# A change to a kernel

A Trainium2 kernel in raw Bass. Each change is traced through the code before it is run; then its result is given, and at the end why.

## The inputs

From the reference program:

~~~python
kernel_name = 'mk_macaron_d1_jaxref_r8_90a7e0'
_drawn_inputs = setup_inputs
def setup_inputs(seed: int=0):
    np.random.seed(seed)
    _w = jnp.asarray
    def _L0_attn_setup():
        import jax, jax.numpy as jnp
        import numpy as np
        N_HEAD = 16
        EPS = 1e-05
        ROPE_BASE = 10000.0
        key = jax.random.key(seed)
        ks = jax.random.split(key, 6)
        B, T, C = (2, 256, 128)
        s = 0.02
        return {'x': jax.random.normal(ks[0], (B, T, C), dtype=jnp.float32), 'wq': jax.random.normal(ks[1], (C, C), dtype=jnp.float32) * s, 'wk': jax.random.normal(ks[2], (C, C), dtype=jnp.float32) * s, 'wv': jax.random.normal(ks[3], (C, C), dtype=jnp.float32) * s, 'wproj': jax.random.normal(ks[4], (C, C), dtype=jnp.float32) * s, 'g_rms': jnp.ones((C // N_HEAD,), dtype=jnp.float32)}
    _L0_attn_in = _L0_attn_setup()
    def _L0_ffn_setup():
        import jax, jax.numpy as jnp
        import numpy as np
        D_MODEL, D_FF, N_EXP = (128, 512, 8)
        key = jax.random.key(seed)
        ks = jax.random.split(key, 8)
        s = lambda fan_in: 1.0 / np.sqrt(fan_in)
        x = jax.random.normal(ks[0], (4, 256, D_MODEL), dtype=jnp.float32)
        Wr = jax.random.uniform(ks[1], (N_EXP, D_MODEL), jnp.float32, -s(D_MODEL), s(D_MODEL))
        br = jax.random.uniform(ks[2], (N_EXP,), jnp.float32, -s(D_MODEL), s(D_MODEL))
        W1 = jax.random.uniform(ks[3], (N_EXP, D_FF, D_MODEL), jnp.float32, -s(D_MODEL), s(D_MODEL))
        b1 = jax.random.uniform(ks[4], (N_EXP, D_FF), jnp.float32, -s(D_MODEL), s(D_MODEL))
        W2 = jax.random.uniform(ks[5], (N_EXP, D_MODEL, D_FF), jnp.float32, -s(D_FF), s(D_FF))
        b2 = jax.random.uniform(ks[6], (N_EXP, D_MODEL), jnp.float32, -s(D_FF), s(D_FF))
        return {'x': x, 'Wr': Wr, 'br': br, 'W1': W1, 'b1': b1, 'W2': W2, 'b2': b2}
    _L0_ffn_in = _L0_ffn_setup()
    _d = {'L0_attn_x': _L0_attn_in['x'], 'L0_attn_wq': _L0_attn_in['wq'], 'L0_attn_wk': _L0_attn_in['wk'], 'L0_attn_wv': _L0_attn_in['wv'], 'L0_attn_wproj': _L0_attn_in['wproj'], 'L0_attn_g_rms': _L0_attn_in['g_rms'], 'L0_ffn_Wr': _L0_ffn_in['Wr'], 'L0_ffn_br': _L0_ffn_in['br'], 'L0_ffn_W1': _L0_ffn_in['W1'], 'L0_ffn_b1': _L0_ffn_in['b1'], 'L0_ffn_W2': _L0_ffn_in['W2'], 'L0_ffn_b2': _L0_ffn_in['b2']}
    _x0 = _d['L0_attn_x']
    _d['L0_attn_x'] = jax.random.normal(jax.random.fold_in(jax.random.key(seed), 1), (16, 256, 128), dtype=_x0.dtype)
    del _x0
    return _d
def setup_inputs(seed=0):
    import zlib
    import numpy as np
    out = dict(_drawn_inputs(seed))
    spreads = {'L0_attn_g_rms': (1.0, 0.6)}
    factors = {'L0_attn_wq': 6.196, 'L0_attn_wk': 8.0, 'L0_attn_wv': 5.443, 'L0_attn_wproj': 5.307}
    for name, (base, spread) in spreads.items():
        noise = np.random.default_rng([zlib.crc32(name.encode()), seed]).standard_normal(out[name].shape)
        drawn = base * np.exp(spread * noise) if base else spread * noise
        out[name] = jnp.asarray(drawn.astype(out[name].dtype))
    for name, factor in factors.items():
        out[name] = (out[name] * factor).astype(out[name].dtype)
    return out
~~~

## The kernel

This version passes the check below. Parts that the changes do not touch are left out, as marked.

~~~python
import concourse.bass as bass
from concourse import mybir
from contextlib import ExitStack
import numpy as np
P = 128
SEQ_TILES = 2
N_SEQ = 16
N_TILES = N_SEQ * SEQ_TILES
T = SEQ_TILES * P
N_HEAD = 16
HD = P // N_HEAD
N_EXP = 8
D_FF = 512
FC = D_FF // P
EPS = 1e-5
S_TILES = N_TILES + N_EXP - 1
CH = 4
N_CHUNK = N_TILES // CH
GH = 4
N_GRP = N_HEAD // GH
R_XS = 7
R_WS = 3
R_YS = 4
LEAD = 5
SPLIT = 3 * HD
R_QK = 8
R_V = 5
MAX_LEAD = 6
QKT_LEAD = 7
FIRST = -20
N_LOT = 1 + N_CHUNK
ROW = P + 3
CAP = N_TILES * P + P
ROUTE_LOTS = ((0, 24), (24, 28), (28, 32))
NORM_AT = {60: 1}
INVERSE_AT = {53: 0, 61: 1}
LOGITS_AT = {61: 1}
HOT_AT = {55: 0, 61: 1}
SEEN_AT = {56: 0, 61: 1}
RANK_AT = {57: 0, 62: 1}
PLACE_AT = {58: 0, 62: 1}
TABLE_AT = 59
FULL = ROUTE_LOTS[0][1] - N_EXP + 1
TAIL = 64
SENT_LOT = 1
SPARE = N_TILES - ROUTE_LOTS[SENT_LOT][1] + 1
AHEAD = 7
DRAIN_FIRST = {0: (64,), 1: (65,)}
DRAIN_SECOND = {2: (66, 67), 3: (68,)}
LAST = {"norm": 4, "inverse": 5, "logits": 5, "hot": 5, "seen": 6, "rank": 8, "place": 7, "ends": 8, "table": 9}
XN4_LATE = -2
HIGH_AT = {-12: 0, -5: 1}
GATHER_STEP = [-14, -14, -10, -10, -9, -5, -3, -1, -6, -3, -2, 1, 2, 5, 6, 9, 10, 13, 14, 17, 18, 21, 22, 25]
def program(nc, x, wqkvT, wpT, g_rms, wrT, br, w1T, b1, w2T, b2,
            ident, before, ones, expert_rank, tile_start, rope_cos, rope_sin, out):
    F32, F32R, I32, BF16 = mybir.dt.float32, mybir.dt.float32r, mybir.dt.int32, mybir.dt.bfloat16
    ALU, ACT, AX = mybir.AluOpType, mybir.ActivationFunctionType, mybir.AxisListType.X
    ds = bass.ds
    rows = nc.dram_tensor("rows", [N_TILES * P, P + 2], F32).ap()
    slots = nc.dram_tensor("slots", [N_EXP * CAP + P, ROW], F32).ap()
    mid = nc.dram_tensor("mid", [S_TILES * P, P], F32).ap()
    x_tiles = x.rearrange("(j p) d -> p j d", p=P)
    row_tiles = rows.rearrange("(j p) d -> p j d", p=P)
    ctx = ExitStack()
    with ctx:
        def sb(name, shape, dt=F32):
            return ctx.enter_context(nc.sbuf_tensor(name, shape, dt))
        def pb(name, shape=(P, 512), dt=F32):
            return ctx.enter_context(nc.psum_tensor(name, list(shape), dt))
        def sem(name):
            return ctx.enter_context(nc.semaphore(name))
        XX = sb("XX", [P, N_TILES, ROW])
        X, Rstd, NegMr, Id = XX[:, :, 0:P], XX[:, :, P], XX[:, :, P + 1], XX[:, :, P + 2].bitcast(I32)
        XN = sb("XN", [P, 2 * SEQ_TILES, P])
# ... lines 75 to 86 left out
        I = sb("I", [P, P])
# ... lines 88 to 124 left out
        Done = sb("Done", [P, N_EXP + 1])
        Run = sb("Run", [P, len(ROUTE_LOTS), N_EXP])
        Place = sb("Place", [P, N_TILES, N_EXP])
        Mod = sb("Mod", [P, N_TILES], I32)
# ... lines 129 to 153 left out
        XT = Sq[:].rearrange("p u q t d -> p u (q t d)")
# ... lines 155 to 160 left out
        HL = sb("HL", [P, 2, 2, SEQ_TILES, N_HEAD, 4, HD], F32R)
# ... lines 162 to 168 left out
        PS = pb("PS", [P, 8, 512])
# ... lines 170 to 175 left out
        step_done = sem("step_done")
# ... lines 177 to 194 left out
        sent_ready = sem("sent_ready")
        lot_out = [sem(f"lot_out{i}") for i in range(len(ROUTE_LOTS))]
        lot_ready = sem("lot_ready")
        lg_terms = sem("lg_terms")
# ... lines 199 to 234 left out
        filled7 = sem("filled7")
        emptied7 = sem("emptied7")
# ... lines 237 to 253 left out
        N_ALL = N_SEQ * N_GRP
        N_CONST = 15
        END = N_ALL + 5
        LOT = [None, slice(0, 2), slice(2, CH)] + [slice(CH * c, CH * c + CH) for c in range(1, N_CHUNK)]
        LN = [slice(0, N_TILES)] + LOT[1:] + [slice(a, b) for a, b in ROUTE_LOTS]
        STATS_AT = {(-15, -4, 1)[c - 1] if c < 4 else 8 * c - 26: c + 2 for c in range(1, N_CHUNK)}
        ROOT_AT = {(-14, -3, 2)[c - 1] if c < 4 else 8 * c - 23: c + 2 for c in range(1, N_CHUNK)}
        POOL_LOTS = 6
        EARLY = 8
        GATHER_AT = {}
        for j in range(EARLY, N_TILES):
            GATHER_AT.setdefault(GATHER_STEP[j - EARLY], []).append(j)
        FILL = {-18: 40, -16: 1, -14: 4, -13: 0, -12: 3, -10: 4, -9: 3, -8: 3, -7: 4, -6: 3, -5: 2, -4: 2, -3: 1, -2: 2, -1: 1}
        def lot(j):
            return 1 if j < 2 else 2 + j // CH if j >= CH else 2
        HIGH, LOW = ((0, slice(0, 3, 2)), (1, slice(0, 2))), ((0, 1), (1, 2))
        def group(m):
            return 0 <= m < N_ALL
        def seq(n, lead):
            b, r = divmod(n + lead, N_GRP)
            return b if r == 0 and 0 <= b < N_SEQ else -1
        def score_bank(m, pair):
            return 4 if pair else 0 if m % 2 and group(m + MAX_LEAD) else 2
        def max_bank(m, pair):
            return 2 * ((m + pair) % 2)
        use6, use7 = {}, {}
        for n in range(FIRST, END):
            for what, lead in (("yb", -5), ("nmaxT", 2), ("proj", -8)):
                if seq(n, lead) >= 0:
                    use7[what, seq(n, lead)] = len(use7) + 1
            if seq(n, -7) >= 0 or seq(n, 17) >= 0:
                use7["turn", n] = len(use7) + 1
            if group(n - 1) and n % 2 == 0:
                use6["yu", n // 2 - 1] = len(use6) + 1
# ... lines 288 to 295 left out
        def xt_bank(n):
            return n % 2 if n < S_TILES else 0
        def y_bank(n):
            return 6 + n % 2 if n < S_TILES else 1
        def tile_expert(k, t):
            return (Exp2I if k and t >= FULL else ExpI)[0:1, t:t + 1]
        def count(first, n, u):
            return len([t for t in range(first, n + 1) if t % R_YS == u])
        @block.sync
        def _(sp):
# ... lines 306 to 332 left out
            for b in range(N_SEQ):
                sp.wait_ge(emptied7, use7["nmaxT", b])
                for g in range(N_GRP):
                    sp.dma_start(QkT[SPLIT:P:32, (N_GRP * b + g) % R_QK, 0, :].bitcast(F32),
                                 NmaxT[g:P:32, b % 2, :].bitcast(F32)).then_inc(max_in[(N_GRP * b + g) % R_QK], 16)
            def fetch_tile(t):
                n = S_TILES + t
                if t >= R_XS:
                    sp.wait_ge(y_out[(n - R_XS) % R_YS], 16 * count(S_TILES, n - R_XS, (n - R_XS) % R_YS))
                first = sp.value_load(OffI[0:1, t:t + 1], min_val=0, max_val=N_EXP * CAP)
                sp.dma_start(Xs[:, t % R_XS, :], slots[ds(first, P), :]).then_inc(x2_in[t % R_XS], 16)
            sp.wait_ge(offs_ready, 1)
            sp.wait_ge(lot_out[0], 16 * ROUTE_LOTS[0][1])
            for t in range(AHEAD):
                fetch_tile(t)
# ... lines 348 to 355 left out
            for i in range(1, len(ROUTE_LOTS)):
                sp.wait_ge(lot_out[i], 16 * (ROUTE_LOTS[i][1] - ROUTE_LOTS[i][0]))
            for t in range(FULL, S_TILES):
                fetch_tile(t)
# ... lines 360 to 362 left out
        def _(pool):
# ... lines 364 to 382 left out
                def gather(t):
                    u = t % R_XS
                    if t >= R_XS:
                        pool.wait_ge(y_ready, t - R_XS + 1)
                    pool.indirect_dma_start(
                        Xs[:, u, 0:P + 2], None, rows,
                        bass.IndirectOffsetOnAxis(ap=TokI[:, t:t + 1], axis=0),
                        bounds_check=N_TILES * P - 1, oob_is_err=False).then_inc(xs_in[u], 16)
# ... lines 391 to 395 left out
            def place(i, j):
                if j == ROUTE_LOTS[i][0]:
                    pool.wait_ge(lot_ready, i + 1)
                    if i == SENT_LOT + 1:
                        pool.wait_ge(sent_out, 16 * (N_EXP + 1))
                pool.indirect_dma_start(
                    slots, bass.IndirectOffsetOnAxis(ap=SlotI[:, j:j + 1], axis=0),
                    XX[:, j, :], None,
                    bounds_check=N_EXP * CAP - 1, oob_is_err=False).then_inc(lot_out[i], 16)
            def scatter(t):
                n = S_TILES + t
                pool.wait_ge(y_ready, n + 1)
                pool.indirect_dma_start(
                    out, bass.IndirectOffsetOnAxis(ap=Xs[:, t % R_XS, P + 2:P + 3].bitcast(I32), axis=0),
                    Ys[:, n % R_YS, :], None,
                    bounds_check=N_TILES * P - 1, oob_is_err=False).then_inc(y_out[n % R_YS], 16)
            def fetch(j):
                pool.indirect_dma_start(
                    X[:, j, :], None, mid,
                    bass.IndirectOffsetOnAxis(ap=SlotI[:, j:j + 1], axis=0),
                    bounds_check=S_TILES * P - 1, oob_is_err=False).then_inc(mid_in[lot(j)], 16)
# ... lines 417 to 466 left out
            def split(b):
# ... lines 468 to 470 left out
                if b >= 2:
                    pool.wait_ge(filled7, use7["qkT", N_GRP * (b - 2) + N_GRP - 1])
                n = SEQ_TILES * N_HEAD
                if b >= len(HIGH_AT):
# ... lines 475 to 497 left out
            lot_layernorm(N_LOT + 1)
            r = slice(*ROUTE_LOTS[0])
            shape = [P, r.stop - r.start, N_EXP]
            pool.wait_ge(ln_rstd, N_LOT + 2)
            nc.gpsimd.tensor_tensor(NegMr[:, r], Mean[:, r], Rstd[:, r], ALU.mult).then_inc(lg_terms, 1)
            pool.wait_ge(emptied7, use7["proj", r.stop // SEQ_TILES - 1])
            nc.gpsimd.tensor_tensor(Lg[:, r], Lg[:, r], Rstd[:, r].unsqueeze(2).to_broadcast(shape), ALU.mult).then_inc(lg_terms, 1)
            pool.wait_ge(lg_terms, 2)
            nc.gpsimd.tensor_scalar(NegMr[:, r], NegMr[:, r], -1.0, None, ALU.mult).then_inc(ln_shift, 1)
            nc.gpsimd.tensor_tensor(Lg[:, r], Lg[:, r], Br[:].unsqueeze(1).to_broadcast(shape), ALU.add).then_inc(lg_ready, 1)
            for i in range(2):
                for j in range(*ROUTE_LOTS[i]):
                    place(i, j)
            last = list(range(*ROUTE_LOTS[2]))
            for t in range(S_TILES):
                if t >= LAST["place"] and last:
# ... lines 514 to 516 left out
        def _(pe):
            def turn_chunk(c, bank):
                for u in range(CH):
                    last = nc.tensor.transpose(PS[:, bank, u * P:(u + 1) * P], X[:, CH * c + u, :], I[:])
                last.then_inc(xnT_ps, 1)
            def logits(c, bank):
                pe.wait_ge(xnT_ready, c + 1)
                for u in range(CH):
                    j = CH * c + u
                    last = nc.tensor.matmul(PS[:, bank, j * N_EXP:(j + 1) * N_EXP],
                                            XT[:, c % 2, u * P:(u + 1) * P], WrC,
                                            start=True, stop=True)
                last.then_inc(logits_ps, 1)
            def totals():
                pe.wait_ge(totals_ready, 1)
                tot = Seen[:, N_TILES - 1, :]
                nc.tensor.matmul(PS[:, 3, 0:N_EXP], Before[:], tot, start=True, stop=True)
                nc.tensor.matmul(PS[:, 3, N_EXP:2 * N_EXP], Ones[:], tot, start=True, stop=True).then_inc(counts_ps, 1)
            def rank(i):
                pe.wait_ge(emptied7, use7["rank", i] - 1)
                pe.wait_ge(totals_ready, i + 2)
                if i:
                    nc.tensor.matmul(PS[:, 7, 0:N_EXP], Ones[:], Run[:, i - 1, :], start=True, stop=False)
                last = nc.tensor.matmul(PS[:, 7, 0:N_EXP], Before[:], Seen[:, ROUTE_LOTS[i][1] - 1, :], start=(i == 0), stop=True)
                last = nc.tensor.matmul(PS[:, 7, N_EXP:2 * N_EXP], Ones[:], Run[:, i, :], start=True, stop=True)
                last.then_inc(filled7, 1)
            def invert():
                pe.wait_ge(ids_ready, 2)
                for j in range(N_TILES):
                    if j % (N_TILES // 2) == 0:
                        pe.wait_ge(at_col, 2 * j // N_TILES + 1)
                    last = nc.tensor.matmul(PS[:, 3, 0:2 * S_TILES], AtCol[:, j, :],
                                            Ids[:, j, :, :].rearrange("p a t -> p (a t)"),
                                            start=(j == 0), stop=(j == N_TILES - 1))
                last.then_inc(tok_ps, 1)
            def experts(k):
                K0 = k * S_TILES
                def x_transpose(t):
                    n = K0 + t
                    pe.wait_ge(xr_ready, n + 1)
                    if n >= (1 if k else 2):
                        pe.wait_ge(xsT_ready, n if k else n - 1)
                    nc.tensor.transpose(PS[:, xt_bank(n), 0:P], Xr[:, n % 2, :], I[:]).then_inc(xsT_ps, 1)
                def up(t):
                    n = K0 + t
                    pe.wait_ge(xsT_ready, n + 1)
                    pe.wait_ge(ws_ready, n + 1)
                    if n >= 2:
                        pe.wait_ge(hA_ready, n - 1)
                        pe.wait_ge(hB_ready, n - 1)
                    for c in range(FC):
                        last = nc.tensor.matmul(PS[:, 2 + 2 * (n % 2) + c // 2, (c % 2) * P:(c % 2 + 1) * P],
                                                Ws[:, n % R_WS, c * P:(c + 1) * P], XsT[:, n % 2, :],
                                                start=True, stop=True)
                    last.then_inc(h_ps, 1)
                def down(t):
                    n = K0 + t
                    e = pe.value_load(tile_expert(k, t), min_val=0, max_val=N_EXP - 1)
                    pe.wait_ge(hA_ready, n + 1)
                    pe.wait_ge(hB_ready, n + 1)
                    if n >= (1 if k else 2):
                        pe.wait_ge(y_ready, n if k else n - 1)
                    for c in range(FC):
                        last = nc.tensor.matmul(PS[:, y_bank(n), 0:P], HsT[:, n % 2, c, :],
                                                W2[:, ds(e * D_FF + c * P, P)], start=(c == 0), stop=(c == FC - 1))
                    last.then_inc(y_ps, 1)
                pe.wait_ge(slots_ready, k + 1)
                x_transpose(0)
                for t in range(S_TILES + 1):
                    if k:
                        for n in DRAIN_FIRST.get(t, ()):
                            step(n)
                        if t == LAST["rank"]:
                            rank(len(ROUTE_LOTS) - 1)
                        if t == FULL:
                            pe.wait_ge(slots_ready, 3)
                    if t < S_TILES:
                        up(t)
                    if k:
                        for n in DRAIN_SECOND.get(t, ()):
                            step(n)
                    if t + 1 < S_TILES:
# ... lines 599 to 601 left out
            def fill_const(count):
                for _ in range(count):
                    nc.tensor.matmul(PS[:, 7, :], Col[:], Col[:].unsqueeze(1).to_broadcast([P, 4, P]), start=True, stop=True)
# ... lines 605 to 628 left out
            def project_qkv(b, tt):
                if tt == 0:
                    pe.wait_ge(emptied7, use7["turn", N_GRP * b - 17])
                if use6[f"qkv{tt}", b] > 1:
                    pe.wait_ge(emptied6, use6[f"qkv{tt}", b] - 1)
                nc.tensor.matmul(PS[:, 6, 0:3 * P + N_EXP], XnT[:, b % 2, tt * P:(tt + 1) * P], Wqkv[:],
                                 start=True, stop=True).then_inc(filled6, 1)
            def qk_transpose(m):
# ... lines 637 to 639 left out
                if g == 0:
                    pe.wait_ge(hl_ready, b + 1)
                before7 = [k for k, v in use7.items() if v == use7["qkT", m] - 1]
                if before7 and before7[0][0] != "qkT":
                    pe.wait_ge(emptied7, use7["qkT", m] - 1)
                for qk in range(2):
                    for tt in range(SEQ_TILES):
# ... lines 647 to 649 left out
            def max_scores(m, pair):
                if pair == 0:
                    pe.wait_ge(emptied7, use7["qkT", m])
                if pair == 0 and m:
                    pe.wait_ge(smax_ready, 2 * m)
                if pair == 1 and group(m - MAX_LEAD):
                    pe.wait_ge(exp_ready, 2 * (m - MAX_LEAD) + 1)
                elif pair == 1 and m:
                    pe.wait_ge(smax_ready, 2 * m - 1)
                for tt in range(SEQ_TILES):
                    for h in (2 * pair, 2 * pair + 1):
                        rows = slice(32 * h, 32 * h + SPLIT)
                        last = nc.tensor.matmul(PS[:, max_bank(m, pair) + h % 2, tt * T:(tt + 1) * T],
                                                QkT[rows, m % R_QK, 0, tt * P:(tt + 1) * P],
                                                QkT[rows, m % R_QK, 1, :], start=True, stop=True)
                last.then_inc(smax_ps, 1)
            def max_transpose(b):
                pe.wait_ge(smax_ready, 2 * N_GRP * (b + 1))
                if not group(N_GRP * b - 2 + MAX_LEAD):
                    pe.wait_ge(emptied7, use7["nmaxT", b] - 1)
                for tt in range(SEQ_TILES):
                    last = nc.tensor.transpose(PS[:, 7, tt * P:(tt + 1) * P], Smax[:, b % 2, tt, :], I[:])
                last.then_inc(filled7, 1)
            def scores(m):
                b, g = divmod(m, N_GRP)
                pe.wait_ge(max_in[m % R_QK], 16 * (m // R_QK + 1))
                pe.wait_ge(smax_ready, min(2 * (m + MAX_LEAD - 1) + 1, 2 * N_ALL))
                if m:
                    pe.wait_ge(exp_ready, 2 * m)
                for c in range(SEQ_TILES):
                    for h in range(GH):
                        rows = slice(32 * h, 32 * h + SPLIT + 1)
                        last = nc.tensor.matmul(PS[:, score_bank(m, h // 2) + h % 2, c * T:(c + 1) * T],
                                                QkT[rows, m % R_QK, 1, c * P:(c + 1) * P],
                                                QkT[rows, m % R_QK, 0, :], start=True, stop=True)
                last.then_inc(score_ps, 1)
# ... lines 686 to 699 left out
            def y_transpose(b):
                pe.wait_ge(emptied6, use6["yu", 2 * b + 1])
                for tt in range(SEQ_TILES):
                    for p in range(2):
                        at = (2 * tt + p) * P
                        last = nc.tensor.transpose(PS[:, 7, at:at + P], YuT[:, (2 * b + p) % N_GRP, tt * P:(tt + 1) * P], I[:])
                last.then_inc(filled7, 1)
            def turn(n):
                b, c = seq(n, -7), seq(n, 17)
                if b >= 0:
                    pe.wait_ge(emptied7, use7["yb", b])
                    for tt in range(SEQ_TILES):
                        last = nc.tensor.transpose(PS[:, 7, tt * P:(tt + 1) * P], Yn[:, tt, :], I[:])
                if c >= 0:
                    pe.wait_ge(xn_seq, c + 1)
                    for tt in range(SEQ_TILES):
                        last = nc.tensor.transpose(PS[:, 7, T + tt * P:T + (tt + 1) * P], XN[:, SEQ_TILES * (c % 2) + tt, :], I[:])
                last.then_inc(filled7, 1)
            def project(b):
                pe.wait_ge(emptied7, use7["turn", N_GRP * b + 7])
                if b == 0:
                    pe.wait_ge(wpr_ready, 1)
                for tt in range(SEQ_TILES):
                    last = nc.tensor.matmul(PS[:, 7, tt * (P + N_EXP):(tt + 1) * (P + N_EXP)], YnT[:, tt * P:(tt + 1) * P], Wp[:],
                                            start=True, stop=True)
                last.then_inc(filled7, 1)
            def fill(n):
                for _ in range(FILL.get(n, 0)):
                    nc.tensor.matmul(PS[:, 5, :], AtCol[:, 0, :], AtCol[:, 0:4, :].rearrange("p j d -> p (j d)"),
                                     start=True, stop=True)
            pe.wait_ge(wp_in, 16 * N_HEAD)
            pe.wait_ge(xsT_ready, S_TILES)
            nc.tensor.transpose(PS[:, 1, 0:P], Wp[:, 0:P], I[:]).then_inc(wpT_ps, 1)
            pe.wait_ge(wpT_ready, 1)
            nc.tensor.matmul(PS[:, 1, P:P + N_EXP], WpT[:], WrC, start=True, stop=True).then_inc(wpr_ps, 1)
            def step(n):
                fill(n)
                if group(n):
                    scores(n)
                if group(n + MAX_LEAD):
                    max_scores(n + MAX_LEAD, 0)
                else:
                    for key in (("yb", seq(n, -5)), ("proj", seq(n, -8)), ("turn", n)):
                        if use7.get(key, 0) > 1:
                            pe.wait_ge(emptied7, use7[key] - 1)
                if seq(n, -5) >= 0:
                    y_transpose(seq(n, -5))
                if seq(n, 2) >= 0:
                    max_transpose(seq(n, 2))
                if seq(n, -8) >= 0:
                    project(seq(n, -8))
                if ("turn", n) in use7:
                    turn(n)
                if group(n - 1):
                    values(n - 1)
                if group(n + QKT_LEAD) and not group(n - 1):
                    qk_transpose(n + QKT_LEAD)
                if group(n + MAX_LEAD):
                    max_scores(n + MAX_LEAD, 1)
                if group(n + QKT_LEAD) and group(n - 1):
                    qk_transpose(n + QKT_LEAD)
                if seq(n, 16) >= 0:
                    project_qkv(seq(n, 16), 0)
                if seq(n, 14) >= 0:
                    project_qkv(seq(n, 14), 1)
                if n in RANK_AT:
                    rank(RANK_AT[n])
            for n in range(FIRST, TAIL):
                step(n)
            experts(1)
        @block.scalar
        def _(act):
            def copy(dst, src):
                return nc.scalar.activation(dst, src, ACT.Copy)
            def inverse_deviation(i):
                r = LN[i]
                act.wait_ge(ln_var, i + 1)
                nc.scalar.activation(LnVar[:, r], Var[:, r], ACT.Ln).then_inc(ln_log, 1)
                act.wait_ge(ln_log, i + 1)
                nc.scalar.activation(Rstd[:, r], LnVar[:, r], ACT.Exp, scale=-0.5).then_inc(ln_rstd, 1)
                if 1 <= i <= N_LOT:
                    nc.scalar.activation(Std[:, r], LnVar[:, r], ACT.Exp, scale=0.5).then_inc(std_ready, 1)
            def chunk_copy(c, bank):
                act.wait_ge(xnT_ps, c + 1)
                if c >= 2:
                    act.wait_ge(logits_ps, c - 1)
                copy(XT[:, c % 2, :], PS[:, bank, :]).then_inc(xnT_ready, 1)
            def ids():
                act.wait_ge(at_tile, 1)
                act.wait_ge(const_done, N_CONST)
                nc.scalar.activation(Ids[:, :, 1, :], AtTile[:], ACT.Copy, scale=Row[:, 0:1]).then_inc(ids_ready, 1)
            def experts(k):
                K0 = k * S_TILES
                def x_evacuate(t):
                    n = K0 + t
                    act.wait_ge(xsT_ps, n + 1)
                    if n >= 2:
                        act.wait_ge(h_ps, n - 1)
                    copy(XsT[:, n % 2, :], PS[:, xt_bank(n), 0:P]).then_inc(xsT_ready, 1)
                def relu(t):
                    n = K0 + t
                    act.wait_ge(h_ps, n + 1)
                    act.wait_ge(bs_ready, n + 1)
                    if n >= 2:
                        act.wait_ge(y_ps, n - 1)
                    for c in range(2):
                        last = nc.scalar.activation(HsT[:, n % 2, c, :], PS[:, 2 + 2 * (n % 2), c * P:(c + 1) * P],
                                                    ACT.Relu, bias=Bs[:, n % 2, c:c + 1])
                    last.then_inc(hA_ready, 1)
                def w_copy(t):
                    n = K0 + t
                    e = act.value_load(tile_expert(k, t), min_val=0, max_val=N_EXP - 1)
                    if n >= R_WS:
                        act.wait_ge(h_ps, n - R_WS + 1)
                    copy(Ws[:, n % R_WS, :], W1[:, ds(e * D_FF, D_FF)]).then_inc(ws_ready, 1)
                def begin():
                    act.wait_ge(slots_ready, k + 1)
                    act.wait_ge(w_in, 16 * 8)
                    for t in range(R_WS):
                        w_copy(t)
                def run():
                    x_evacuate(0)
                    for t in range(S_TILES):
                        if k:
                            for n in DRAIN_FIRST.get(t, ()):
                                step(n)
                            if t == LAST["inverse"]:
                                inverse_deviation(N_LOT + len(ROUTE_LOTS))
                        relu(t)
                        if t + 1 < S_TILES:
# ... lines 830 to 834 left out
                        if k:
                            for n in DRAIN_SECOND.get(t, ()):
                                step(n)
                return begin, run
# ... lines 839 to 853 left out
            def exps(m, pair):
                if pair == 0:
                    act.wait_ge(score_ps, m + 1)
                nc.scalar.activation(Pt[:, m % 2, 2 * pair:2 * pair + 2, :, :].rearrange("p h c t -> p (h c t)"),
                                     PS[:, score_bank(m, pair):score_bank(m, pair) + 2, :].rearrange("p h t -> p (h t)"),
                                     ACT.Exp, bias=1.0).then_inc(exp_ready, 1)
            def yu_copy(j):
                b = j // 2
                act.wait_ge(filled6, use6["yu", j])
                if b >= 2:
                    act.wait_ge(filled7, use7["yb", b - 2])
                copy(YuT[:, j % N_GRP, :], PS[:, 6, 0:T]).then_inc(emptied6, 1)
            def max_copy(b):
                act.wait_ge(filled7, use7["nmaxT", b])
                if b >= 2:
                    act.wait_ge(score_ps, N_GRP * (b - 1))
                nc.scalar.activation(NmaxT[:, b % 2, :], PS[:, 7, 0:T], ACT.Copy, bias=-1.0, scale=-1.0).then_inc(emptied7, 1)
            def turn_copy(n):
                b, c = seq(n, -7), seq(n, 17)
                act.wait_ge(filled7, use7["turn", n])
                if b >= 0:
                    last = copy(YnT[:], PS[:, 7, 0:T])
                if c >= 0:
                    if c >= 2:
                        act.wait_ge(filled6, use6["qkv1", c - 2])
                    last = copy(XnT[:, c % 2, 0:T], PS[:, 7, T:2 * T])
                last.then_inc(emptied7, 1)
# ... lines 881 to 893 left out
            def qkT_copy(m):
                act.wait_ge(filled7, use7["qkT", m])
                if m >= R_QK:
                    act.wait_ge(score_ps, m - R_QK + 1)
                copy(QkT[:, m % R_QK].rearrange("p q t -> p (q t)"), PS[:, 7, :]).then_inc(emptied7, 1)
            def inverse_root(b):
                u = b % 2
                act.wait_ge(ss_ready, b + 1)
                if b >= 2:
                    act.wait_ge(rn_ready, b - 1)
                nc.scalar.activation(Rr[:, u], Ss[:, u], ACT.Ln).then_inc(ln_ready, 1)
                act.wait_ge(ln_ready, b + 1)
                nc.scalar.activation(Rr[:, u], Rr[:, u], ACT.Exp, scale=-0.5).then_inc(rr_ready, 1)
            def high(b):
                u, n = b % 2, SEQ_TILES * N_HEAD
                act.wait_ge(rn_ready, b + 1)
                for qk, slots in HIGH:
                    hl = HL[:, u, qk].rearrange("p t h s d -> p (t h) s d")
                    last = copy(hl[:, :, slots, :], Rn[:, u, n * qk:n * qk + n].unsqueeze(2).to_broadcast([P, n, 2, HD]))
                last.then_inc(hi_ready, 1)
            begin, run = experts(1)
            def step(n):
                if group(n):
                    exps(n, 0)
                if seq(n, 2) >= 0:
                    max_copy(seq(n, 2))
                if ("turn", n) in use7:
                    turn_copy(n)
                if group(n):
                    exps(n, 1)
                if group(n - 1) and n % 2 == 0:
                    yu_copy(n // 2 - 1)
                if group(n + QKT_LEAD):
                    qkT_copy(n + QKT_LEAD)
                if n in ROOT_AT:
                    inverse_deviation(ROOT_AT[n])
                if seq(n, 12) >= 0:
                    inverse_root(seq(n, 12))
                if seq(n, 16) >= 0:
                    qkv_copy(seq(n, 16), 0)
                if seq(n, 14) >= 0:
                    qkv_copy(seq(n, 14), 1)
                if n in HIGH_AT:
                    high(HIGH_AT[n])
                if n in INVERSE_AT:
                    inverse_deviation(N_LOT + 1 + INVERSE_AT[n])
            for n in range(FIRST, TAIL):
                step(n)
# ... lines 942 to 945 left out
        def _(dve):
            def link(ins):
                links[0] += 1
                ins.then_inc(step_done, 1)
                dve.wait_ge(step_done, links[0])
            links = [0]
            tt_, ts_ = nc.vector.tensor_tensor, nc.vector.tensor_scalar
            def stats(r, done):
                for j in range(r.start, r.stop):
                    last = nc.vector.bn_stats(St[:, j, :], X[:, j, :])
                last.then_inc(done, 1)
            def layernorm(i):
                r = LN[i]
                if 1 <= i <= N_LOT:
                    dve.wait_ge(lot_stats, i)
                else:
                    dve.wait_ge(stats_done, N_CHUNK + (r.stop // SEQ_TILES if i else 0))
                tt_(Mean[:, r], St[:, r, 1], St[:, r, 4], ALU.add)
                tt_(Dm[:, r], St[:, r, 1], St[:, r, 4], ALU.subtract)
                link(tt_(Var[:, r], St[:, r, 2], St[:, r, 5], ALU.add))
                ts_(Mean[:, r], Mean[:, r], 0.5, None, ALU.mult)
                link(tt_(Dm[:, r], Dm[:, r], Dm[:, r], ALU.mult))
                link(nc.vector.scalar_tensor_tensor(out=Var[:, r], in0=Dm[:, r], scalar=P / 4.0, in1=Var[:, r],
                                                    op0=ALU.mult, op1=ALU.add))
                ts_(Var[:, r], Var[:, r], 1.0 / P, EPS, ALU.mult, ALU.add).then_inc(ln_var, 1)
            def row_shift(i):
                r = slice(*ROUTE_LOTS[i - 1]) if i else slice(0, N_TILES)
                dve.wait_ge(ln_rstd, N_LOT + 1 + i if i else 1)
                nc.vector.scalar_tensor_tensor(out=NegMr[:, r], in0=Mean[:, r], scalar=-1.0, in1=Rstd[:, r],
                                               op0=ALU.mult, op1=ALU.mult).then_inc(ln_shift, 1)
            def scaled_logits(r, logits):
                shape = [P, r.stop - r.start, N_EXP]
                link(tt_(Lg[:, r], logits, Rstd[:, r].unsqueeze(2).to_broadcast(shape), ALU.mult))
                link(tt_(Lg[:, r], Lg[:, r], Br[:].unsqueeze(1).to_broadcast(shape), ALU.add))
            def one_hot(r):
                shape = [P, r.stop - r.start, N_EXP]
                over_experts = lambda a: a.unsqueeze(2).to_broadcast(shape)
                ranks = Rank[:].unsqueeze(1).to_broadcast(shape)
                link(nc.vector.tensor_reduce(Mx[:, r], Lg[:, r], AX, ALU.max))
                link(tt_(Hot[:, r], Lg[:, r], over_experts(Mx[:, r]), ALU.is_ge))
                link(tt_(Lg[:, r], Hot[:, r], ranks, ALU.mult))
                link(nc.vector.tensor_reduce(Mx[:, r], Lg[:, r], AX, ALU.max))
                link(tt_(Hot[:, r], ranks, over_experts(Mx[:, r]), ALU.is_equal))
            def seen(r):
                for e in range(N_EXP):
                    last = nc.vector.tensor_tensor_scan(Seen[:, r, e], OneCol[:, r], Hot[:, r, e], 0.0, ALU.mult, ALU.add)
                return last
            def slot_numbers(r):
                shape = [P, r.stop - r.start, N_EXP]
                link(tt_(Place[:, r], Seen[:, r], Base[:].unsqueeze(1).to_broadcast(shape), ALU.add))
                link(tt_(Place[:, r], Place[:, r], Hot[:, r], ALU.mult))
                link(nc.vector.tensor_reduce(SlotF[:, r], Place[:, r], AX, ALU.add))
                return nc.vector.tensor_copy(SlotI[:, r], SlotF[:, r])
            def whole_tiles(counts, up):
                shift = P.bit_length() - 1
                link(ts_(PadI[:], counts, float(P - 1 if up else 0), None, ALU.add))
                link(ts_(PadI[:], PadI[:], shift, shift, ALU.logical_shift_right, ALU.logical_shift_left))
                link(nc.vector.tensor_copy(Pad[:], PadI[:]))
            def ends():
                link(nc.vector.tensor_tensor_scan(End[:], OneCol[:, 0:N_EXP], Pad[:], 0.0, ALU.mult, ALU.add))
            def tile_experts(a, b, into):
                shape = [P, b - a, N_EXP]
                link(tt_(ExpC[:, a:b], End[:].unsqueeze(1).to_broadcast(shape),
                         Start[:, 0:b - a].unsqueeze(2).to_broadcast(shape), ALU.is_le))
                link(nc.vector.tensor_reduce(ExpF[:, a:b], ExpC[:, a:b], AX, ALU.add))
                return ts_(into[:, a:b], ExpF[:, a:b], float(N_EXP - 1), None, ALU.min)
            def tile_offsets(a, b):
                shape = [P, b - a, N_EXP]
                link(tt_(ExpC[:, a:b], ExpC[:, a:b], Gap[:].unsqueeze(1).to_broadcast(shape), ALU.mult))
                link(nc.vector.tensor_reduce(OffF[:, a:b], ExpC[:, a:b], AX, ALU.add))
                link(tt_(OffF[:, a:b], OffF[:, a:b], Start[:, 0:b - a], ALU.add))
            def lot_logits(i):
                r = slice(*ROUTE_LOTS[i])
                row_shift(i + 1)
                dve.wait_ge(emptied7, use7["proj", r.stop // SEQ_TILES - 1])
                scaled_logits(r, Lg[:, r])
            def lot_seen(i):
                a, b = ROUTE_LOTS[i]
                link(seen(slice(a, b)))
                if i == 0:
                    run = nc.vector.tensor_copy(Run[:, 0, :], Seen[:, b - 1, :])
                else:
                    run = tt_(Run[:, i, :], Run[:, i - 1, :], Seen[:, b - 1, :], ALU.add)
                run.then_inc(totals_ready, 1)
            def lot_place(i):
                dve.wait_ge(filled7, use7["rank", i])
                if i == SENT_LOT:
                    tt_(SentI[:], PS[:, 7, N_EXP:2 * N_EXP], Region[:], ALU.add).then_inc(sent_ready, 1)
                else:
                    link(nc.vector.tensor_copy(Counts[:], PS[:, 7, N_EXP:2 * N_EXP]))
                nc.vector.scalar_tensor_tensor(out=Base[:], in0=PS[:, 7, 0:N_EXP], scalar=-1.0, in1=Region[:],
                                               op0=ALU.add, op1=ALU.add).then_inc(emptied7, 1)
                dve.wait_ge(emptied7, use7["rank", i])
                slot_numbers(slice(*ROUTE_LOTS[i])).then_inc(lot_ready, 1)
            def full_table():
                whole_tiles(Counts[:], False)
                ends()
                link(ts_(Gap[:], Pad[:], -1.0, float(CAP), ALU.mult, ALU.add))
                tile_experts(0, FULL, ExpI).then_inc(slots_ready, 1)
                dve.wait_ge(slots_ready, 2)
                tile_offsets(0, FULL)
                nc.vector.tensor_copy(OffI[:, 0:FULL], OffF[:, 0:FULL]).then_inc(offs_ready, 1)
                link(ts_(End[:], End[:], float(FULL * P), None, ALU.min))
                nc.vector.tensor_copy(Done[:, 0:1], End[:, 0:1])
                link(tt_(Done[:, 1:N_EXP], End[:, 1:N_EXP], End[:, 0:N_EXP - 1], ALU.subtract))
            def rest_ends():
                whole_tiles(Counts[:], True)
                link(tt_(Pad[:], Pad[:], Done[:, 0:N_EXP], ALU.subtract))
                ends()
                link(tt_(Gap[:], Done[:, 1:N_EXP + 1], Done[:, 0:N_EXP], ALU.subtract))
                link(tt_(Gap[:], Gap[:], Pad[:], ALU.subtract))
                link(ts_(Gap[:], Gap[:], float(CAP), None, ALU.add))
            def rest_table():
                tile_experts(FULL, S_TILES, Exp2I).then_inc(slots_ready, 1)
                dve.wait_ge(slots_ready, 3)
                tile_offsets(FULL, S_TILES)
                ts_(OffI[:, FULL:S_TILES], OffF[:, FULL:S_TILES], Done[:, 0:1], float(N_EXP * CAP), ALU.add, ALU.min)\
                    .then_inc(offs_ready, 1)
            def route():
# ... lines 1065 to 1102 left out
            def experts(k):
                K0 = k * S_TILES
                def scale(t):
                    n = K0 + t
                    u = t % R_XS
                    dve.wait_ge([xs_in, x2_in][k][u], 16 * (t // R_XS + 1))
                    if n >= 2:
                        dve.wait_ge(xsT_ps, n - 1)
                    ts_(Xr[:, n % 2, :], Xs[:, u, 0:P], Xs[:, u, P:P + 1], Xs[:, u, P + 1:P + 2],
                        ALU.mult, ALU.add).then_inc(xr_ready, 1)
                def load(t):
                    n = K0 + t
                    e = dve.value_load(tile_expert(k, t), min_val=0, max_val=N_EXP - 1)
                    if n >= 2:
                        dve.wait_ge(hA_ready, n - 1)
                        dve.wait_ge(hB_ready, n - 1)
                    nc.vector.tensor_copy(Bs[:, n % 2, :], B1T[:, ds(e * FC, FC)]).then_inc(bs_ready, 1)
                    xs = Xs[:, t % R_XS, 0:P]
                    tt_(xs, xs, B2[:, ds(e * P, P)], ALU.add).then_inc(xb_ready, 1)
                def relu(t):
                    n = K0 + t
                    dve.wait_ge(h_ps, n + 1)
                    dve.wait_ge(bs_ready, n + 1)
                    if n >= 2:
                        dve.wait_ge(y_ps, n - 1)
                    for c in range(2, FC):
                        last = ts_(HsT[:, n % 2, c, :], PS[:, 3 + 2 * (n % 2), (c - 2) * P:(c - 1) * P],
                                   Bs[:, n % 2, c:c + 1], 0.0, ALU.add, ALU.max)
                    last.then_inc(hB_ready, 1)
                def output(t):
                    n = K0 + t
                    dve.wait_ge(y_ps, n + 1)
                    dve.wait_ge(xb_ready, n + 1)
                    if n >= R_YS:
                        if n - R_YS < S_TILES:
                            dve.wait_ge(y_kept[n % R_YS], 16 * count(0, n - R_YS, n % R_YS))
                        else:
                            dve.wait_ge(y_out[n % R_YS], 16 * count(S_TILES, n - R_YS, n % R_YS))
                    nc.vector.scalar_tensor_tensor(out=Ys[:, n % R_YS, :], in0=PS[:, y_bank(n), 0:P], scalar=0.5,
                                                   in1=Xs[:, t % R_XS, 0:P],
                                                   op0=ALU.mult, op1=ALU.add).then_inc(y_ready, 1)
# ... lines 1144 to 1146 left out
                for t in range(S_TILES + 1):
# ... lines 1148 to 1157 left out
                    if k:
                        for n in DRAIN_FIRST.get(t, ()) + DRAIN_SECOND.get(t, ()):
                            step(n)
                        last_lot(t)
            def reload(i):
                dve.wait_ge(mid_in[i], 16 * (LOT[i].stop - LOT[i].start))
                stats(LOT[i], lot_stats)
# ... lines 1165 to 1178 left out
            for qk in range(2):
                scale = HD ** -0.5 if qk == 0 else 1.0
                for a, c in ((0, half), (half, 0)):
                    wide = [P, SEQ_TILES, half]
# ... lines 1183 to 1194 left out
            def xn(b):
                dve.wait_ge(ln_rstd, lot(SEQ_TILES * b) + 1)
                if b >= 2:
                    dve.wait_ge(filled7, use7["turn", N_GRP * (b - 2) - 17])
                for j in range(SEQ_TILES * b, SEQ_TILES * (b + 1)):
                    last = ts_(XN[:, j % (2 * SEQ_TILES), :], X[:, j, :], Mean[:, j:j + 1], Rstd[:, j:j + 1],
                               ALU.subtract, ALU.mult)
                last.then_inc(xn_seq, 1)
            def sums(b):
                u = b % 2
                dve.wait_ge(emptied6, use6["qkv1", b])
                if b >= 2:
                    dve.wait_ge(rr_ready, b - 1)
                nc.vector.tensor_reduce(Ss[:, u], Sq[:, u].rearrange("p q t (h d) -> p (q t h) d", d=HD),
                                        AX, ALU.add).then_inc(ss_sum, 1)
                dve.wait_ge(ss_sum, b + 1)
                ts_(Ss[:, u], Ss[:, u], 1.0 / HD, EPS, ALU.mult, ALU.add).then_inc(ss_ready, 1)
            def normalise(b):
                u = b % 2
                dve.wait_ge(rr_ready, b + 1)
                dve.wait_ge(rot_ready, SEQ_TILES * (b + 1))
                if b >= 2:
                    dve.wait_ge(hl_ready, b - 1)
                n = SEQ_TILES * 2 * N_HEAD
                tt_(Rn[:, u], Rot[:, u].rearrange("p q t (h d) -> p (q t h) d", d=HD),
                    Rr[:, u].unsqueeze(2).to_broadcast([P, n, HD]), ALU.mult).then_inc(rn_ready, 1)
            def low(b):
                u, n = b % 2, SEQ_TILES * N_HEAD
                dve.wait_ge(hi_ready, b + 1)
                for qk, lo in LOW:
                    hl = HL[:, u, qk].rearrange("p t h s d -> p (t h) s d")
                    last = tt_(hl[:, :, lo, :], Rn[:, u, n * qk:n * qk + n], hl[:, :, 0, :].bitcast(F32), ALU.subtract)
                last.then_inc(hl_ready, 1)
            def maxima(m, pair):
                b, g = divmod(m, N_GRP)
                dve.wait_ge(smax_ps, 2 * m + pair + 1)
                if b >= 2:
                    dve.wait_ge(filled7, use7["nmaxT", b - 2])
                at = 64 * pair + g
                nc.vector.tensor_reduce(Smax[:, b % 2, :, at:at + 33:32].rearrange("p t h -> p h t"),
                                        PS[:, max_bank(m, pair):max_bank(m, pair) + 2, :].rearrange("p h (t s) -> p h t s", s=T),
                                        AX, ALU.max).then_inc(smax_ready, 1)
            def y_normalise(b):
                dve.wait_ge(filled7, use7["yb", b])
                yb = PS[:, 7, :].rearrange("p (n r) -> p n r", r=32)[:, :, 0:2 * (HD + 1)].rearrange("p n (j r) -> p n j r", j=2)
                nc.vector.reciprocal(Rden[:], yb[:, :, :, HD]).then_inc(rden_ready, 1)
                dve.wait_ge(rden_ready, b + 1)
                if b >= 1:
                    dve.wait_ge(filled7, use7["turn", N_GRP * (b - 1) + 7])
                tt_(Yn[:].rearrange("p t (n j d) -> p (t n) j d", j=2, d=HD), yb[:, :, :, 0:HD],
                    Rden[:].unsqueeze(3).to_broadcast([P, SEQ_TILES * N_HEAD // 2, 2, HD]), ALU.mult)\
                    .then_inc(emptied7, 1)
            def residual(b):
                dve.wait_ge(filled7, use7["proj", b])
                xs = X[:, SEQ_TILES * b:SEQ_TILES * (b + 1), :]
                ps = PS[:, 7, 0:SEQ_TILES * (P + N_EXP)].rearrange("p (t d) -> p t d", d=P + N_EXP)
                lg = Lg[:, SEQ_TILES * b:SEQ_TILES * (b + 1), :]
                dve.wait_ge(logit_in, b + 1)
                tt_(xs, ps[:, :, 0:P], xs, ALU.add)
                tt_(lg, ps[:, :, P:P + N_EXP], lg, ALU.add).then_inc(emptied7, 1)
                dve.wait_ge(emptied7, use7["proj", b])
                stats(slice(SEQ_TILES * b, SEQ_TILES * b + SEQ_TILES), stats_done)
            def step(n):
                if group(n + MAX_LEAD):
                    maxima(n + MAX_LEAD, 0)
                if seq(n, -5) >= 0:
                    y_normalise(seq(n, -5))
                if seq(n, -8) >= 0:
                    residual(seq(n, -8))
                if group(n + MAX_LEAD):
                    maxima(n + MAX_LEAD, 1)
                if seq(n, 20) >= 0 and n != XN4_LATE - 2:
                    xn(seq(n, 20))
                if n == XN4_LATE:
                    xn(4)
                if n == FIRST:
                    reload(2)
                    layernorm(2)
                if n in STATS_AT:
                    reload(STATS_AT[n])
                    if STATS_AT[n] < POOL_LOTS:
                        layernorm(STATS_AT[n])
                if seq(n, 13) >= 0:
                    sums(seq(n, 13))
                if seq(n, 11) >= 0 and n != -7:
                    normalise(seq(n, 11))
                if n == -11:
                    low(0)
                if n == -6:
                    normalise(1)
                if n in PLACE_AT:
                    lot_place(PLACE_AT[n])
                if n in NORM_AT:
                    layernorm(N_LOT + 1 + NORM_AT[n])
                if n in LOGITS_AT:
                    lot_logits(LOGITS_AT[n])
                if n in HOT_AT:
                    if HOT_AT[n] == 0:
                        dve.wait_ge(lg_ready, 1)
                    one_hot(slice(*ROUTE_LOTS[HOT_AT[n]]))
                if n in SEEN_AT:
                    lot_seen(SEEN_AT[n])
                if n == TABLE_AT:
                    full_table()
            def last_lot(t):
                i = len(ROUTE_LOTS) - 1
                if t == LAST["norm"]:
                    layernorm(N_LOT + 1 + i)
                if t == LAST["logits"]:
                    lot_logits(i)
                if t == LAST["hot"]:
                    one_hot(slice(*ROUTE_LOTS[i]))
                if t == LAST["seen"]:
                    lot_seen(i)
                if t == LAST["place"]:
                    lot_place(i)
                if t == LAST["ends"]:
                    rest_ends()
                if t == LAST["table"]:
                    rest_table()
            for n in range(FIRST, TAIL):
                step(n)
            link(nc.vector.memset(Done[:, N_EXP:N_EXP + 1], 0.0))
            experts(1)
def kernel(**inputs):
    import concourse.bacc as bacc
    from concourse.bass_utils import run_bass_kernel_spmd
    def lay(a):
        return np.ascontiguousarray(a)
    a = {n.replace("L0_attn_", "").replace("L0_ffn_", ""): np.asarray(v) for n, v in inputs.items()}
    inv_freq = (1.0 / np.float32(10000.0) ** (np.arange(0, HD, 2, dtype=np.float32) / np.float32(HD))).astype(np.float32)
    freqs = np.outer(np.arange(T, dtype=np.float32), inv_freq).astype(np.float32)
    def bf16(v):
        import ml_dtypes
        return v.astype(ml_dtypes.bfloat16).astype(np.float32).reshape(SEQ_TILES, P, HD // 2).transpose(1, 0, 2)
    cos, sin = bf16(np.cos(freqs)), bf16(np.sin(freqs))
    row = np.arange(P)
    arrays = {
        "x": lay(a["x"].reshape(N_TILES * P, P)),
        "wqkvT": lay(np.concatenate([a["wq"].T, a["wk"].T, a["wv"].T], 1)),
# ... lines 1335 to 1345 left out
        "expert_rank": np.tile(N_EXP - np.arange(N_EXP, dtype=np.float32), (P, 1)),
# ... lines 1347 to 1351 left out
    args = [nc.dram_tensor(n, v.shape, mybir.dt.from_np(v.dtype), kind="ExternalInput").ap() for n, v in arrays.items()]
    out = nc.dram_tensor("out", (N_TILES * P, P), mybir.dt.float32, kind="ExternalOutput").ap()
# ... lines 1354 to 1357 left out
~~~

## The check

Each version is built for the chip and then run in the instruction-level simulator with its race detector on. The run must end, and the outputs must be finite and agree with the reference within bounds. A version can fail by a data race, a semaphore race, a deadlock, NaN or inf, wrong values, a read of memory that it has not written, or a refusal by the build. The simulator fills memory that was never written with NaN and refuses most reads of bytes that still belong to an earlier tile.

## Change 1, to the kernel above

~~~diff
--- before.py
+++ after.py
@@ -31,14 +31,14 @@
 N_LOT = 1 + N_CHUNK
 ROW = P + 3
 CAP = N_TILES * P + P
-ROUTE_LOTS = ((0, 24), (24, 28), (28, 32))
+ROUTE_LOTS = ((0, 22), (22, 28), (28, 32))
 NORM_AT = {60: 1}
-INVERSE_AT = {53: 0, 61: 1}
+INVERSE_AT = {50: 0, 61: 1}
 LOGITS_AT = {61: 1}
-HOT_AT = {55: 0, 61: 1}
-SEEN_AT = {56: 0, 61: 1}
-RANK_AT = {57: 0, 62: 1}
-PLACE_AT = {58: 0, 62: 1}
+HOT_AT = {52: 0, 61: 1}
+SEEN_AT = {53: 0, 61: 1}
+RANK_AT = {54: 0, 62: 1}
+PLACE_AT = {55: 0, 62: 1}
 TABLE_AT = 59
 FULL = ROUTE_LOTS[0][1] - N_EXP + 1
 TAIL = 64
~~~

### Trace

1. Diff, in order.
 - `ROUTE_LOTS`: lot 0 becomes tiles 0..21 and lot 1 tiles 22..27. It drives slices of Lg, Hot, Seen, Place and SlotI, and the lot_out counts. `FULL` goes from 17 to 15.
 - `INVERSE_AT`: 53 to 50 (ACT, Rstd of lot 0).
 - `HOT_AT`: 55 to 52, and `SEEN_AT`: 56 to 53 (DVE; lg_ready, totals_ready).
 - `RANK_AT`: 57 to 54 (PE, bank 7, filled7).
 - `PLACE_AT`: 58 to 55 (DVE, bank 7, emptied7).

2. Is the smaller lot still enough for FULL whole tiles? 22 tiles of rows over 8 experts leave at most 7 partial tiles, so at least 15 are whole; FULL = 22-8+1 = 15. `fetch_tile` for t<15 rests on `lot_out[0]` at 16*22 = 352, and lot 1 is waited at 16*6 = 96. Both follow the tuple. SPARE = 32-28+1 = 5, unchanged. AHEAD 7 is below 15.

3. Are the inputs of lot 0 ready earlier? Pool waits `use7["proj", r.stop // SEQ_TILES - 1]`, now proj 10. `seq(n,-8)=10` gives n=48, and residual(10) runs on DVE at 48. The ACT inverse at 50 and `one_hot` at 52 come later, and `one_hot` waits lg_ready 1. lot_layernorm is partly left out, so its own waits stay open. Lot 1 at 60/61 needs residual(13), which runs at n=60 ahead of `layernorm` in the same step. Nothing fails here.

4. Who uses bank 7 around the new rank step? qkT runs while n+7<64, so through n=56. nmaxT comes at 50, 54, 58, 62; yb at 53, 57, 61; proj at 52, 56, 60; turn at 51, 55, 59, 63. Old rank 57 lay after the last qkT. New rank 54 lies in a step that has qkT 61. The lines numbering rank and qkT are left out. PE issues qk_transpose(61) and then rank(0). With matching numbering, call rank's use R, so qkT 61 is R-1, turn 55 is R+1 and qkT 62 is R+2. The reverse numbering would make qk_transpose wait for a rank issued after it.

5. Does PE at step 55 wait for rank to be emptied before turn(55)? `group(55+6)` is true, so the `else` branch with `use7[key] - 1` is skipped. `max_scores(61, 0)` waits `emptied7 >= use7["qkT", 61]` = R-1. `turn(55)` has b=12 and waits `use7["yb", 12]`, from step 53. scores(55) waits smax_ready 121 and max_scores(61,0) waits 122, both from DVE step 54. None covers lot_place(0). So PE transposes Yn into PS[:, 7, 0:256] over rank's columns 0:16.

6. Could DVE have read the rank earlier? Its step 55 runs maxima(61,0), then maxima(61,1), then lot_place(0). maxima(61,1) waits smax_ps 124, raised by max_scores(61,1), which PE issues after turn(55). The Trainium skill's TensorE page says matmuls start and complete in program order. The overwrite therefore precedes DVE's read every time: Counts and Base take transposed y values. As a data race this write and read are ordered; the content is lost.

7. What of emptied7? After qkT 61 it stands at R-1. turn_copy(55) on ACT waits filled7 R+1, reads bank 7 and increments. lot_place(0) on DVE waits filled7 R, reads bank 7 and increments. ACT waits for nothing from lot_place, and DVE for nothing from turn_copy. Then `dve.wait_ge(emptied7, use7["rank", i])` asks for R: either increment meets it. If ACT's arrives first, DVE passes before its own Base write is signalled. That is a semaphore race. The two bank 7 reads are also unordered; the Trainium skill's PSUM page counts simultaneous reads by two engines as a collision.

8. Does it hang? PE's qk_transpose(62) has turn as predecessor, so it waits R+1, which both increments reach. rank(0) waits totals_ready 2, from DVE step 53. No cycle.

9. Was the old position safe? At 58 `group(64)` is false, and max_transpose(15) waits `use7["nmaxT", 15] - 1`, that is rank's emptying. In the late steps, this guard exists only from there on. Rank 1 at 62 keeps it.

10. Weighing: the unordered emptied7 increments from ACT and DVE at step 55 are met first, on the printed lines. Beside them stands a possible bank 7 read collision. The corrupted ranks would show as wrong slots later. A semaphore race is the forecast.

Verdict before the run: it fails with a semaphore race (chance of passing: 4 in 100).

### Result

The version failed with a data race.

~~~text
PsumBankConflict: PSUM bank conflict (core 0): DVE READ(PS) and the earlier Activation READ(PS) both use PSUM bank 7, partitions 0-31, and nothing orders them: the earlier instruction is Activation instruction #574 and engine DVE is only synchronized with Activation instructions through #573.
Prior Instruction I-10717 : ACT Activation wait:S[filled7]>=122 out=[dt.float32@YnT_set:[[256, 128], [1, 256]]] in=[dt.float32@PS_set+3584:[[4096, 128], [1, 256]], 0, 1, 0] func=ActivationFunctionType.Copy  update:S[emptied7]++1
Current Instruction I-14161 : DVE TensorCopy wait:S[filled7]>=121 out=[dt.float32@Counts_set:[[8, 128], [1, 8]]] in=[dt.float32@PS_set+3592:[[4096, 128], [1, 8]]]  update:S[step_done]++1
~~~

## Trying a fix

Steps 5 to 7 found it: `filled7>=121` is `lot_place(0)` reading rank, `filled7>=122` is `turn_copy(55)`, Activation instruction #574. `turn(55)` must await emptied7 121. Since `lot_place(0)` sits behind `maxima(61,1)`, that wait alone would deadlock; here placement also moves, to step 54.

~~~diff
--- before.py
+++ after.py
@@ -39,5 +39,5 @@
 SEEN_AT = {53: 0, 61: 1}
 RANK_AT = {54: 0, 62: 1}
-PLACE_AT = {55: 0, 62: 1}
+PLACE_AT = {54: 0, 62: 1}
 TABLE_AT = 59
 FULL = ROUTE_LOTS[0][1] - N_EXP + 1
@@ -706,4 +706,6 @@
                 last.then_inc(filled7, 1)
             def turn(n):
+                if use7["turn", n] > 1:
+                    pe.wait_ge(emptied7, use7["turn", n] - 1)
                 b, c = seq(n, -7), seq(n, 17)
                 if b >= 0:
~~~

PE now holds `turn(55)` until `lot_place(0)` has emptied bank 7, which also orders ACT's read and the emptied7 increment 122 behind 121. At step 54 DVE needs only `rank(0)`, whose totals_ready comes from step 53, so no cycle appears. Other turns repeat a wait that their previous bank 7 use meets. The risk left is the shorter lot and FULL = 15 in lines left out; passing is likely. Chance of passing: 83 in 100.

The patched version passed the check.

The run confirms the wait in `turn` and `PLACE_AT` 54 together; neither hunk ran alone, and the patched version was not run on a chip. It cures the fault, giving up placement at step 55 and the freedom of `turn(55)` to precede it. `max_transpose`, `y_transpose` and `project` still lack such a wait while `group(n + MAX_LEAD)` holds, so with a `rank` moved directly before one of them PE could again write bank 7 before `lot_place` has read the ranks.

## Why change 1 failed

The rule: two engines may not touch one PSUM bank and quadrant unordered, reads included. It comes from the message and from the Trainium skill's PSUM page. Before the change, `rank(0)` at 57 was followed by `max_transpose(15)` at 58, where `group(64)` is false and the emptying was awaited.

A chip would be harmed: by that page colliding reads return wrong data, and `turn(55)` has already overwritten the ranks.

The trace in hindsight. The mechanism was found in steps 5 to 7; step 10 ranked it wrongly. It put the emptied7 increments first and the read collision beside them as merely possible. The order inside `lot_place` was not used. `link(nc.vector.tensor_copy(Counts[:], PS[:, 7, N_EXP:2 * N_EXP]))` is the first access to bank 7 there, and it stands before both the Base write and `dve.wait_ge(emptied7, use7["rank", i])`. The unordered read is therefore met before the wait that either increment could satisfy, and the result reports it as a data race.

The unordered reads of step 7 agree with the message. Following `pe.wait_ge(exp_ready, 2 * (m - MAX_LEAD) + 1)` for m = 61 shows how far DVE is ordered behind ACT: through `exps(55, 0)`, one instruction short of `turn_copy(55)`.

Step 4 has one false number: there is no nmaxT at 62, since `seq(62, 2)` would be 16, which is not below `N_SEQ`, so the last one is at 58. Nothing in the forecast rests on it. Step 2 also miscounts: all eight experts can leave a partial tile, but the rows in those tiles fill at most 7 tiles together, so its 15 whole tiles hold. The semaphore race of step 7 and the lost ranks of step 6 were in no message. Neither is in the patched version, since `turn(55)` there follows the emptying.

To carry over. When a use of a shared PSUM bank moves to another step, check that the next writer waits for its emptying there, and rank the resulting faults by which instruction the reading engine issues first.
